# A change to a kernel

A Trainium2 kernel in raw Bass. Each change is traced through the code before it is run; then its result is given, and at the end why.

## The inputs

The reference program's inputs, by name, type and shape:

~~~text
x: float32 [16, 512, 128]
adj: float32 [512, 512]
L0_gnn_Wg0: float32 [128, 128]
L0_gnn_bg0: float32 [128]
L0_gnn_Wg1: float32 [128, 128]
L0_gnn_bg1: float32 [128]
L0_gnn_Wih: float32 [4, 512, 128]
L0_gnn_Whh: float32 [4, 512, 128]
L0_gnn_bih: float32 [4, 512]
L0_gnn_bhh: float32 [4, 512]
L1_gnn_alpha_train: float32 [512]
L1_gnn_w: float32 [128, 128]
L1_gnn_d: float32 [128]
L1_gnn_fc_in_w: float32 [128, 128]
L1_gnn_fc_in_b: float32 [128]
L2_gnn_W1: float32 [128, 128]
L2_gnn_b1: float32 [128]
L2_gnn_W2: float32 [128, 128]
L2_gnn_b2: float32 [128]
L3_gnn_W_lin: float32 [128, 128]
L3_gnn_W_val: float32 [128, 128]
L3_gnn_a: float32 [4, 32]
L3_gnn_W_out: float32 [128, 128]
L3_gnn_src: int32 [256]
L3_gnn_dst: int32 [256]
~~~

## The kernel

This version passes the check below. Parts that the changes do not touch are left out, as marked.

~~~python
from contextlib import ExitStack
import concourse.bass as bass
import numpy as np
from concourse import mybir
F32 = mybir.dt.float32
I32 = mybir.dt.int32
ALU = mybir.AluOpType
ACT = mybir.ActivationFunctionType
AX = mybir.AxisListType
ds = bass.ds
P = 128
N = 512
C = N // P
B = 16
D = 128
TINY = 1e-30
HOUSE = N - 2
class Link:
    def __init__(self, eng, sem, lag=0):
        self.eng, self.sem, self.lag, self.n = eng, sem, lag, 0
    def __call__(self, ins):
        self.n += 1
        ins.then_inc(self.sem, 1)
        if self.n > self.lag:
            self.eng.wait_ge(self.sem, self.n - self.lag)
    def start(self, ins):
        self.n += 1
        ins.then_inc(self.sem, 1)
    def wait(self, back=0):
        self.eng.wait_ge(self.sem, self.n - back)
    def flush(self):
        self.eng.wait_ge(self.sem, self.n)
    def now(self, ins):
        self.n += 1
        ins.then_inc(self.sem, 1)
        self.flush()
    def restart(self):
        self.eng.sem_clear(self.sem)
        self.n = 0
def magnitude(dve, out, x):
    return dve.scalar_tensor_tensor(out=out, in0=x, scalar=-1.0, in1=x, op0=ALU.mult, op1=ALU.max)
def take(eng, sem, n=1):
    eng.wait_ge(sem, n)
    eng.sem_inc(sem, -n)
def allocators(nc, ctx):
    def sb(name, shape, dt=F32):
        return ctx.enter_context(nc.sbuf_tensor(name, shape, dt))
    def ps(name, shape, dt=F32):
        return ctx.enter_context(nc.psum_tensor(name, shape, dt))
    def sem(name):
        return ctx.enter_context(nc.semaphore(name))
    return sb, ps, sem
def laplacian(nc, k, adj):
    with ExitStack() as ctx:
        sb, ps, sem = allocators(nc, ctx)
        sums = sb("sums", [P, 8, C])
        dsel = sb("dsel", [P, C, P])
        dinv_row = ps("dinv_row", [P, N])
        turned = ps("turned", [P, 2, N])
# ... lines 60 to 64 left out
        root_ready = sem("root_ready")
        diag_ready = sem("diag_ready")
        row_ready = sem("row_ready")
        dve_link = sem("lap_dve_link")
# ... lines 69 to 74 left out
        def _(pool):
            link = Link(pool, pool_link)
            link(pool.memset(k.ones[:], 1.0))
            pool.affine_select(out=k.ident[:], in_=k.ones[:], compare_op=ALU.is_equal, fill=0.0, base=0,
                               pattern=[[-1, P]], channel_multiplier=1).then_inc(consts, 1)
            pool.iota(k.iota[:], pattern=[[1, N]], base=0, channel_multiplier=0,
                      allow_small_or_imprecise_dtypes=True).then_inc(consts, 1)
            pool.iota(k.node[:], pattern=[[P, C]], base=0, channel_multiplier=1,
                      allow_small_or_imprecise_dtypes=True).then_inc(consts, 1)
        @block.tensor
        def _(pe):
# ... lines 86 to 95 left out
            for c in range(C):
                last = pe.matmul(dinv_row[:, c * P:(c + 1) * P], k.ones[:], dsel[:, c, :], start=True, stop=True)
            last.then_inc(row_ready, 1)
        @block.scalar
        def _(act):
            act.wait_ge(deg_ready, 1)
            act.activation(sums[:, 5, :], sums[:, 4, :], ACT.Sqrt).then_inc(root_ready, 1)
        @block.vector
        def _(dve):
            link = Link(dve, dve_link)
            rows, cols, diag, good, deg, root, inv, tmp = (sums[:, i, :] for i in range(8))
            dve.wait_ge(adj_loaded, 16)
            dve.wait_ge(consts, 3)
            link(dve.tensor_reduce(rows, k.adj[:], AX.X, ALU.add))
            for c in range(C):
                link(dve.tensor_tensor(dsel[:, c, :], k.adj[:, c, c * P:(c + 1) * P], k.ident[:], ALU.mult))
            link(dve.tensor_reduce(diag, dsel[:], AX.X, ALU.add))
# ... lines 113 to 116 left out
            link(dve.tensor_reduce(cols, k.adj_t[:], AX.X, ALU.add))
            link(dve.tensor_tensor(deg, rows, cols, ALU.add))
            link(dve.tensor_tensor(deg, deg, diag, ALU.subtract))
            link(dve.tensor_scalar(good, deg, 0.0, None, ALU.is_gt))
            link(dve.tensor_tensor(deg, deg, good, ALU.mult))
            link(dve.tensor_tensor(deg, deg, good, ALU.subtract))
            dve.tensor_scalar(deg, deg, 1.0, None, ALU.add).then_inc(deg_ready, 1)
            dve.wait_ge(root_ready, 1)
            link(dve.reciprocal(inv, root))
            link(dve.tensor_tensor(inv, inv, deg, ALU.mult))
            link(dve.tensor_tensor(root, root, inv, ALU.add))
            link(dve.tensor_scalar(root, root, 0.5, None, ALU.mult))
            link(dve.reciprocal(inv, root))
# ... lines 130 to 135 left out
            dve.wait_ge(row_ready, 1)
# ... lines 137 to 143 left out
NB = 32
def tridiagonal(nc, k):
    with ExitStack() as ctx:
        sb, ps, sem = allocators(nc, ctx)
        BF16 = mybir.dt.bfloat16
        PARTS = 3
        A = sb("A", [P, C, N])
# ... lines 151 to 158 left out
        xx_sum = sb("xx_sum", [P, 2])
# ... lines 160 to 163 left out
        prod = sb("prod_vw", [P, C, 2 * NB])
        corr = sb("corr", [P, C])
        prod2 = sb("prod2_vw", [P, C, 2 * NB])
        corr2 = sb("corr2", [P, C])
        ae = sb("ae", [P, C])
        ax = sb("ax", [P, C])
        side = sb("side", [P, C])
        te = sb("te", [P, C])
        masks = sb("masks", [P, 2, C])
        v_low = sb("v_low", [P, C])
# ... lines 174 to 176 left out
        root = sb("root", [P, 1])
        tiny = sb("tiny", [P, 1])
        sc = sb("sc", [P, 12])
        vw_t = sb("vw_t", [2 * NB, N])
        wv_t = sb("wv_t", [2 * NB, N])
        change = ps("change", [P, C, N])
        row_e = ps("row_e", [P, 2 * NB])
        coef = ps("coef", [P, 2 * NB])
        product = ps("product", [P, C, PARTS])
        totals = ps("totals", [P, 4])
        square, alpha, s, pv = (totals[:, i:i + 1] for i in range(4))
# ... lines 188 to 190 left out
        row_ready = sem("row_ready2")
        x_ready = sem("x_ready")
        coef_ready = sem("coef_ready")
        xx_ready = sem("xx_ready")
        sums_ready = sem("sums_ready")
        root_ready = sem("root_ready2")
        parts_ready = sem("parts_ready")
        product_ready = sem("product_ready")
        tau_ready = sem("tau_ready")
# ... lines 200 to 205 left out
        dve_link = sem("tri_dve_link")
# ... lines 207 to 209 left out
        sgn, q, nb, half, tau, tau2, hk, nv1, g = (sc[:, i:i + 1] for i in range(9))
        def panels(eng, panel):
            for c0 in range(C):
                whole = P // NB - (c0 == C - 1)
                with eng.Fori(0, whole) as i:
                    panel(c0, i * NB + c0 * P, NB)
            panel(C - 1, N - NB, HOUSE - (N - NB))
        def flat(ap):
            return ap.rearrange("p c o -> p (c o)")
        @block.gpsimd
        def _(pool):
            link = Link(pool, pool_link)
# ... lines 222 to 226 left out
            for t, value in ((k.refl, 0.0), (k.tau, 0.0), (k.off, 0.0), (tiny, TINY)):
                pool.memset(t[:], value).then_inc(set_up, 1)
        @block.tensor
        def _(pe):
            def panel(c0, base, steps):
                o = c0 * P
                take(pe, panel_clear)
                near = range(c0, min(c0 + 2, C))
                with pe.Fori(0, steps) as _:
                    take(pe, grown, 2)
                    take(pe, x_ready)
# ... lines 238 to 246 stand in the diff
                    last.then_inc(row_ready, 1)
                    take(pe, parts_ready)
                    for r in range(c0, C):
                        for c in range(c0, C):
                            for i in range(PARTS):
                                last = pe.matmul(product[:, r, :], parts[:, i, c, r * P:(r + 1) * P], x_parts[:, c, :],
                                                 start=(c == c0 and i == 0), stop=(c == C - 1 and i == PARTS - 1))
                    last.then_inc(product_ready, 1)
                    take(pe, pp_ready)
                    pe.matmul(totals[:, 2:4], k.ones[:], pp_sum[:], start=True, stop=True).then_inc(dot_ready, 1)
# ... lines 257 to 267 left out
            for c in range(C):
                pe.matmul(change[:, 0, c * P:(c + 1) * P], k.ones[:], first[:, c, 0:P], start=True, stop=True)
            pe.matmul(change[:, 1, 0:P], k.ones[:], first[:, 0, P:2 * P], start=True, stop=True).then_inc(set_up, 1)
        @block.scalar
        def _(act):
            link = Link(act, act_link)
            act.wait_ge(set_up, 5)
            def panel(c0, base, steps):
                v = xezv[:, 3, c0:C]
                with act.Fori(0, steps) as j:
                    row = base + j
                    take(act, sums_ready)
                    act.activation(root[:], square, ACT.Sqrt, bias=tiny[:]).then_inc(root_ready, 1)
                    take(act, tau_ready)
                    link(act.copy(wv[:, c0:C, ds(j + NB, 1)], v.unsqueeze(2)))
                    link(act.copy(vw[:, c0:C, ds(j, 1)], v.unsqueeze(2)))
                    link(act.activation(k.off[:, ds(row, 1)], nb, ACT.Copy, scale=-1.0))
                    link(act.copy(k.tau[:, ds(row, 1)], tau))
                    link(act.copy(k.refl[:, c0:C, ds(row, 1)], v.unsqueeze(2)))
                    act.nop().then_inc(v_spread, 1)
                    link.restart()
# ... lines 289 to 292 left out
        def _(dve):
            link = Link(dve, dve_link)
            dve.wait_ge(set_up, 5)
            link(dve.tensor_scalar(A[:], k.neg[:], -1.0, None, ALU.mult))
            link(dve.memset(xezv[:], 0.0))
            link.restart()
            def panel(c0, base, steps):
# ... lines 300 to 302 left out
                low, lower = (masks[:, i, c0:C] for i in range(2))
                live = vw[:, c0:C, :]
                a, a_rest = A[:, c0:C, o:N], rest[:, c0:C, o:N]
                a_parts = [parts[:, i, c0:C, o:N] for i in range(PARTS)]
                def wide(ap):
                    return ap.unsqueeze(1).broadcast_to([P, n, 2 * NB])
                link.start(dve.memset(vw[:], 0.0))
                link.start(dve.memset(wv[:], 0.0))
                link.start(dve.tensor_copy(e, flat(first[:, c0:C, ds(base, 1)])))
                link.start(dve.tensor_tensor(x, flat(A[:, c0:C, ds(base, 1)]), flat(below[:, c0:C, ds(base, 1)]), ALU.mult))
                link(dve.tensor_copy(a_parts[0], a))
                dve.nop().then_inc(grown, 2)
                dve.nop().then_inc(x_ready, 1)
                link(dve.tensor_tensor(a_rest, a, a_parts[0], ALU.subtract))
                link(dve.tensor_copy(a_parts[1], a_rest))
                link(dve.tensor_tensor(a_parts[2], a_rest, a_parts[1], ALU.subtract))
                dve.nop().then_inc(panel_clear, 1)
                link.restart()
                def step(j):
                    row = base + j
                    link.start(dve.tensor_tensor(xx[:, :, c0:C], xezv[:, 0:2, c0:C],
                                                 xezv[:, 0:1, c0:C].broadcast_to([P, 2, n]), ALU.mult))
                    link.start(dve.tensor_copy(x_parts[:, c0:C, 0], x))
                    link.wait(1)
                    dve.tensor_reduce(xx_sum[:], xx[:, :, c0:C], AX.X, ALU.add).then_inc(xx_ready, 1)
                    link.wait()
                    link(dve.tensor_tensor(x_rest[:, c0:C], x, x_parts[:, c0:C, 0], ALU.subtract))
                    link.start(dve.tensor_copy(x_parts[:, c0:C, 1], x_rest[:, c0:C]))
                    link.start(dve.tensor_copy(low, flat(below[:, c0:C, ds(row, 1)])))
# ... lines 332 to 372 stand in the diff
                    link(dve.tensor_tensor(p[:, c0:C], ax[:, c0:C], side[:, c0:C], ALU.add))
                    link(dve.tensor_tensor(pp[:, :, c0:C], xezv[:, 2:4, c0:C],
                                           p[:, c0:C].unsqueeze(1).broadcast_to([P, 2, n]), ALU.mult))
                    dve.tensor_reduce(pp_sum[:], pp[:, :, c0:C], AX.X, ALU.add).then_inc(pp_ready, 1)
                    link.start(dve.scalar_tensor_tensor(out=side[:, c0:C], in0=p[:, c0:C], scalar=tau, in1=lower,
                                                        op0=ALU.mult, op1=ALU.mult))
                    link.start(dve.scalar_tensor_tensor(out=tp[:, c0:C], in0=p[:, c0:C], scalar=tau, in1=low,
                                                        op0=ALU.mult, op1=ALU.mult))
                    link.wait(1)
                    link.start(dve.scalar_tensor_tensor(out=base_x[:, c0:C], in0=side[:, c0:C], scalar=nv1, in1=ae[:, c0:C],
                                                        op0=ALU.mult, op1=ALU.add))
                    link(dve.tensor_copy(e, flat(first[:, c0:C, ds(row + 1, 1)])))
                    take(dve, v_spread)
                    take(dve, dot_ready)
                    link.start(dve.tensor_tensor(hk, pv, tau2, ALU.mult))
                    link.start(dve.scalar_tensor_tensor(out=x, in0=v_low[:, c0:C], scalar=s, in1=base_x[:, c0:C],
                                                        op0=ALU.mult, op1=ALU.add))
                    link.wait(1)
                    for t, col in ((wv, j), (vw, j + NB)):
                        dve.scalar_tensor_tensor(out=flat(t[:, c0:C, ds(col, 1)]), in0=v, scalar=hk,
# ... lines 393 to 401 stand in the diff
                dve.tensor_copy(vw_t[:, o:N], change[0:2 * NB, 0, o:N]).then_inc(sides_ready, 1)
                take(dve, change_ready)
                link(dve.tensor_tensor(a, a, change[:, c0:C, o:N], ALU.subtract))
                link.restart()
            panels(dve, panel)
            for c in range(C):
                link(dve.tensor_tensor(first[:, c, 0:P], A[:, c, c * P:(c + 1) * P], k.ident[:], ALU.mult))
            link(dve.tensor_scalar(first[:, 0, P:2 * P], k.ident[:], A[:, C - 1, N - 2:N - 1], None, ALU.mult))
            dve.nop().then_inc(set_up, 1)
# ... lines 411 to 417 stand in the diff
def eigenvalues(nc, k):
    L = C * CUTS
    H = N // 2
    BF16 = mybir.dt.bfloat16
    EXPONENT, TOP = 0x7F800000, 0x7F000000
    with ExitStack() as ctx:
        sb, ps, sem = allocators(nc, ctx)
        rows = sb("rows2", [P, 2, H])
        off2 = sb("off2", [P, 2, H])
        span = sb("span", [P, N])
        bound = sb("bound", [P, 1])
        width = sb("width", [P, 1])
        steps = sb("steps", [P, CUTS])
        cut = sb("cut", [P, C, CUTS])
        term = sb("term", [P, 2, L])
        size2 = sb("size2", [P, 2, 2, L], I32)
        size = sb("size", [P, 2, L], I32)
        poly = sb("poly", [P, 2, 2, BLOCK + 2, L])
        prod = sb("prod", [P, 2, 2, BLOCK, L])
        sign = sb("signs", [P, 2, 2, BLOCK, L], BF16)
        identb = sb("identb", [P, P], BF16)
# ... lines 439 to 448 stand in the diff
        prod_free = sem("prod_free")
        sign_full = sem("sign_full")
# ... lines 451 to 456 stand in the diff
        flat = cut[:].rearrange("p g j -> p (g j)")
# ... lines 458 to 464 stand in the diff
                    pool.tensor_tensor(prod[:, b], poly[:, b, :, 1:BLOCK + 1, :], poly[:, b, :, 2:BLOCK + 2, :],
                                       ALU.mult).then_inc(prod_full, 1)
                    pool.drain().then_inc(poly_free, 1)
# ... lines 468 to 474 stand in the diff
                    act.activation(sign[:, b], prod[:, b], ACT.Sign).then_inc(sign_full, 1)
                    act.drain().then_inc(prod_free, 1)
        @block.tensor
# ... lines 478 to 484 stand in the diff
                    for b in range(2):
                        take(pe, sign_full)
                        for way in range(2):
                            last = pe.matmul(total[:], identb[:], sign[:, b, way].rearrange("p s l -> p (s l)"),
# ... lines 489 to 494 stand in the diff
            dve.memset(zero[:], 0.0).then_inc(set_up, 1)
            dve.tensor_copy(identb[:], k.ident[:]).then_inc(set_up, 1)
            link(dve.tensor_copy(rows[:, 0, :], k.diag[:, 0:H]))
            link(dve.tensor_copy(rows[:, 1, :], k.diag[:, H:N][:, ::-1]))
            link(dve.memset(off2[:], 0.0))
            for way, src in ((0, k.off[:, 0:H - 1]), (1, k.off[:, H:N - 1][:, ::-1])):
                link(dve.scalar_tensor_tensor(out=off2[:, way, 1:H], in0=src, scalar=-1.0, in1=src,
                                              op0=ALU.mult, op1=ALU.mult))
            link(magnitude(dve, span[:], k.diag[:]))
            link(magnitude(dve, k.work[:], k.off[:]))
            link(dve.tensor_tensor(span[:], span[:], k.work[:], ALU.add))
# ... lines 506 to 525 stand in the diff
                with dve.Fori(0, H // BLOCK // 2) as i:
                    for b in range(2):
                        for s in range(BLOCK):
                            row = i * (2 * BLOCK) + (b * BLOCK + s)
                            for way in range(2):
                                pair(dve.scalar_tensor_tensor(out=term[:, way, :], in0=flat, scalar=rows[:, way, ds(row, 1)],
                                                              in1=poly[:, b, way, s + 1, :], op0=ALU.subtract, op1=ALU.mult))
                            for way in range(2):
                                pair(dve.scalar_tensor_tensor(out=poly[:, b, way, s + 2, :], in0=poly[:, b, way, s, :],
                                                              scalar=off2[:, way, ds(row, 1)], in1=term[:, way, :],
                                                              op0=ALU.mult, op1=ALU.subtract))
                        pair.flush()
                        dve.nop().then_inc(poly_full, 1)
                        newest = poly[:, b, :, BLOCK:BLOCK + 2, :]
                        pair.now(dve.tensor_scalar(size2[:], newest.bitcast(I32), EXPONENT, None, ALU.bitwise_and))
                        pair.now(dve.tensor_tensor(size[:], size2[:, :, 0, :], size2[:, :, 1, :], ALU.max))
                        pair.now(dve.tensor_scalar(size[:], size[:], -1.0, float(TOP), ALU.mult, ALU.add))
                        take(dve, poly_free)
                        pair.now(dve.tensor_tensor(poly[:, 1 - b, :, 0:2, :], newest,
                                                   size[:].bitcast(F32).unsqueeze(2).broadcast_to([P, 2, 2, L]), ALU.mult))
                    pair.restart()
                p0, p1, r0, r1 = (poly[:, 0, way, s, :] for way in range(2) for s in range(2))
                e = k.off[:, H - 1:H]
# ... lines 549 to 552 left out
                link(dve.tensor_tensor(m[0], m[0], m[1], ALU.subtract))
                for j, y in ((0, m[0]), (1, r0), (2, p1), (3, r1)):
                    link(dve.tensor_scalar(m[j], y, 0.0, 2.0, ALU.is_ge, ALU.mult))
                    link(dve.tensor_scalar(m[j], m[j], -1.0, None, ALU.add))
                link(dve.tensor_tensor(m[0], m[0], m[2], ALU.mult))
                link(dve.tensor_tensor(m[0], m[0], m[3], ALU.subtract))
                link(dve.tensor_tensor(m[0], m[0], m[1], ALU.mult))
                take(dve, total_ready)
# ... lines 561 to 566 stand in the diff
                link(dve.scalar_tensor_tensor(out=k.lam[:], in0=moved[:], scalar=width[:], in1=k.lam[:],
                                              op0=ALU.mult, op1=ALU.add))
                link.restart()
            link(dve.tensor_scalar(width[:], width[:], 0.5, None, ALU.mult))
            link(dve.tensor_scalar(k.lam[:], k.lam[:], width[:], None, ALU.add))
def vectors(nc, k):
    with ExitStack() as ctx:
        sb, _, sem = allocators(nc, ctx)
# ... lines 575 to 583 left out
        root = sb("vroot", [P, C])
        s = sb("s", [P, 24, C])
        one = sb("one", [P, 16])
        root_ready = sem("vroot_ready")
# ... lines 588 to 590 left out
        dve_link = sem("vec_dve_link")
# ... lines 592 to 597 left out
        def _(act):
            act.wait_ge(norm_ready, 1)
            act.activation(root[:], norm[:], ACT.Sqrt).then_inc(root_ready, 1)
        @block.vector
        def _(dve):
            link = Link(dve, dve_link)
# ... lines 604 to 608 left out
            lam_all = k.lam[:].unsqueeze(1).broadcast_to([P, N, C])
            link(dve.tensor_tensor(piv[:, :, 0, :], k.diag[:].unsqueeze(2).broadcast_to([P, N, C]), lam_all, ALU.subtract))
            link(dve.tensor_tensor(piv[:, :, 1, :], k.diag[:, ::-1].unsqueeze(2).broadcast_to([P, N, C]), lam_all,
                                   ALU.subtract))
            link.restart()
            per = 7
            with dve.Fori(0, (N - 1) // per) as i:
                for j in range(per):
                    row = i * per + (j + 1)
                    link(dve.reciprocal(rec[:].rearrange("p t g -> p (t g)"),
                                        piv[:, ds(i * per + j, 1), :, :].rearrange("p o t g -> p (o t g)")))
                    for way in range(2):
                        here = piv[:, ds(row, 1), way, :].rearrange("p o g -> p (o g)")
                        dve.scalar_tensor_tensor(out=here, in0=rec[:, way, :], scalar=sq[:, ds(row, 1), way],
                                                 in1=here, op0=ALU.mult, op1=ALU.add).then_inc(dve_link, 1)
                        link.n += 1
                    link.flush()
                link.restart()
            top = piv[:, :, 0, :].rearrange("p k g -> p g k")
            bottom = piv[:, ::-1, 1, :].rearrange("p k g -> p g k")
            diag = k.diag[:].unsqueeze(1).broadcast_to([P, C, N])
            offs = k.off[:].unsqueeze(1).broadcast_to([P, C, N])
            link(dve.tensor_tensor(gam[:], top, bottom, ALU.add))
            link(dve.tensor_tensor(gam[:], gam[:], diag, ALU.subtract))
            for g in range(C):
                link(dve.tensor_scalar(gam[:, g, :], gam[:, g, :], k.lam[:, g:g + 1], None, ALU.add))
            link(magnitude(dve, gam[:], gam[:]))
            link(dve.tensor_reduce(low[:], gam[:], AX.X, ALU.min))
            for g in range(C):
                link(dve.tensor_scalar(mask[:, g, :], gam[:, g, :], low[:, g:g + 1], None, ALU.is_le))
# ... lines 639 to 643 left out
            link(dve.reciprocal(both, both))
            link(dve.scalar_tensor_tensor(out=up[:], in0=top, scalar=-1.0, in1=offs, op0=ALU.mult, op1=ALU.mult))
            link(dve.memset(down[:, :, 0:1], 0.0))
            link(dve.scalar_tensor_tensor(out=down[:, :, 1:N], in0=bottom[:, :, 1:N], scalar=-1.0,
                                          in1=k.off[:, 0:N - 1].unsqueeze(1).broadcast_to([P, C, N - 1]),
# ... lines 649 to 653 left out
            link(dve.tensor_tensor(k.vec[:], k.vec[:], mask[:], ALU.subtract))
            link(dve.tensor_tensor(gam[:], k.vec[:], k.vec[:], ALU.mult))
            dve.tensor_reduce(norm[:], gam[:], AX.X, ALU.add).then_inc(norm_ready, 1)
            dve.tensor_copy(one[:, 0:1], k.lam[:, C - 1:C]).then_inc(top_ready, 1)
            dve.wait_ge(root_ready, 1)
            link(dve.reciprocal(norm[:], root[:]))
            dve.wait_ge(tops_ready, 1)
            tol, se, ae = one[:, 2:3], one[:, 3:4], one[:, 4:5]
            link(dve.tensor_scalar(tol, one[:, 1:2], 1.0, 8.0 * 2.0 ** -24, ALU.add, ALU.mult))
            a, b, c, d, big, want, sign, c128, c384, t1, t2 = (s[:, j, :] for j in range(11))
            def join(m, c):
                link(dve.tensor_scalar(se, k.off[:, m - 1:m], 0.0, 2.0, ALU.is_ge, ALU.mult))
                link(dve.tensor_scalar(se, se, -1.0, None, ALU.add))
                link(dve.tensor_tensor(ae, se, k.off[:, m - 1:m], ALU.mult))
# ... lines 668 to 671 left out
                link(dve.tensor_tensor(d, a, b, ALU.subtract))
            def signs(out, x, factor=1.0):
                link(dve.tensor_scalar(out, x, 0.0, 2.0 * factor, ALU.is_ge, ALU.mult))
# ... lines 675 to 680 left out
            for m in SPLITS:
                join(m, c)
                link(magnitude(dve, d, d))
                link(dve.tensor_scalar(d, d, ae, 2.0 ** 0.5, ALU.mult, ALU.mult))
# ... lines 685 to 689 left out
                if m == N // 2:
                    link(magnitude(dve, t1, c))
                    link(dve.tensor_scalar(t1, t1, ae, 2.0 / N ** 0.5, ALU.mult, ALU.mult))
                    link(dve.tensor_scalar(t1, t1, tol, None, ALU.is_le))
                    link(dve.tensor_scalar(t2, k.lam[:], k.diag[:, m:m + 1], None, ALU.subtract))
                    link(magnitude(dve, t2, t2))
                    link(dve.tensor_scalar(one[:, 5:6], ae, 2.0, None, ALU.mult))
# ... lines 697 to 703 left out
                link(dve.tensor_tensor(want, want, sign, ALU.subtract))
# ... lines 705 to 709 left out
def back_transform(nc, k):
    LEVELS = 7
    with ExitStack() as ctx:
        sb, ps, sem = allocators(nc, ctx)
# ... lines 714 to 721 left out
        area = ps("area", [P, 4, N])
# ... lines 723 to 725 left out
        dve_link = sem("bt_dve_link")
        block = ctx.enter_context(nc.Block())
        @block.gpsimd
        def _(pool):
            pool.affine_select(out=upper[:], in_=k.ones[:], compare_op=ALU.is_gt, fill=0.0, base=0,
# ... lines 731 to 777 left out
        def _(dve):
# ... lines 779 to 784 left out
            chain = Link(dve, dve_link)
            for c in range(C):
                chain(dve.tensor_tensor(junk[:, c, :], k.tau[:, c * P:(c + 1) * P], k.ident[:], ALU.mult))
# ... lines 788 to 803 left out
            for j in range(1, LEVELS):
# ... lines 805 to 809 left out
                flat = inv[:].rearrange("p b m -> p (b m)")
# ... lines 811 to 828 left out
def load(nc, k, ins):
    with ExitStack() as ctx:
        sb, ps, sem = allocators(nc, ctx)
# ... lines 832 to 834 left out
        square = sb("square", [P, 4, D])
# ... lines 836 to 859 left out
        def _(pool):
# ... lines 861 to 867 left out
            pool.dma_start(k.alpha[:], ins["L1_gnn_alpha_train"].rearrange("(o n) -> o n", o=1)
                           .broadcast_to([P, N])).then_inc(vec, 16)
            for i, name in enumerate(("L3_gnn_src", "L3_gnn_dst")):
                pool.dma_start(k.edge_row[:, i, :], ins[name].rearrange("(o e) -> o e", o=1)
                               .broadcast_to([P, E])).then_inc(vec, 16)
            pool.wait_ge(vec, 16 * 12)
            pool.nop().then_inc(pool_link, 1)
# ... lines 875 to 900 left out
def graph_conv(nc, k):
    with ExitStack() as ctx:
        sb, ps, sem = allocators(nc, ctx)
# ... lines 904 to 984 left out
def lstms(nc, k):
    with ExitStack() as ctx:
        sb, ps, sem = allocators(nc, ctx)
# ... lines 988 to 999 left out
        dve_link = sem("lstm_dve_link")
# ... lines 1001 to 1006 left out
        def _(pe):
            for s, nb, nw in plan:
# ... lines 1009 to 1027 left out
                for slot in range(2):
                    take(pe, state_ready[slot])
                    pe.nop().then_inc(state_ready[slot], 1)
        @block.scalar
        def _(act):
            for slot in range(2):
                act.nop().then_inc(gates_read[slot], 1)
# ... lines 1035 to 1053 left out
        def _(dve):
            link = Link(dve, dve_link)
            for slot in range(2):
                dve.nop().then_inc(state_ready[slot], 1)
# ... lines 1058 to 1081 left out
def add_turned(nc, k):
    with ExitStack() as ctx:
        _, ps, sem = allocators(nc, ctx)
# ... lines 1085 to 1103 left out
def layer_norm(nc, k, tag, out=None):
    R = C * B
    with ExitStack() as ctx:
        sb, _, sem = allocators(nc, ctx)
        mean = sb("mean" + tag, [P, R])
        var = sb("var" + tag, [P, R])
        root = sb("root" + tag, [P, R])
# ... lines 1111 to 1114 left out
        root_ready = sem("root_ready" + tag)
        stored = sem("stored" + tag)
        dve_link = sem("ln_dve" + tag)
        block = ctx.enter_context(nc.Block())
        @block.scalar
        def _(act):
# ... lines 1121 to 1124 left out
            act.activation(root[:], var[:], ACT.Sqrt).then_inc(root_ready, 1)
        @block.vector
        def _(dve):
            link = Link(dve, dve_link)
            per = lambda t, c: t[:, c * B:(c + 1) * B]
            for c in range(C):
                link(dve.tensor_reduce(per(mean, c), k.x[:, c], AX.X, ALU.add))
                link(dve.tensor_scalar(per(mean, c), per(mean, c), 1.0 / D, None, ALU.mult))
                dve.tensor_tensor(k.x[:, c], k.x[:, c], per(mean, c).unsqueeze(2).broadcast_to([P, B, D]),
                                  ALU.subtract).then_inc(centred, 1)
# ... lines 1135 to 1138 left out
            dve.wait_ge(root_ready, 1)
# ... lines 1140 to 1144 left out
        def _(sp):
            if out is not None:
                for c in range(C):
                    sp.wait_ge(dve_link, 3 * C + 2 + c)
                    sp.dma_start(out[:, c * P:(c + 1) * P, :].rearrange("b p d -> p b d"), k.x[:, c]).then_inc(stored, 16)
                sp.wait_ge(stored, 16 * C)
def turn_x(nc, k):
    with ExitStack() as ctx:
        _, ps, sem = allocators(nc, ctx)
# ... lines 1154 to 1177 left out
def diffusion(nc, k):
    dt = 1.0 / STEPS
    from math import comb
    with ExitStack() as ctx:
        sb, ps, sem = allocators(nc, ctx)
        S = sb("S", [P, C, N])
        half = sb("half", [P, N])
# ... lines 1185 to 1197 left out
        dve_link = sem("df_dve")
# ... lines 1199 to 1260 left out
        def _(act):
            act.activation(half[:], k.alpha[:], ACT.Sigmoid).then_inc(sig, 1)
# ... lines 1263 to 1276 left out
        def _(pe):
            pe.wait_ge(dve_link, ready[1])
            pe.matmul(bank[:, 0, 0:D], k.sq_t[:, 0, :], scaled[:], start=True, stop=True).then_inc(pe_done, 1)
            for j in range(2, STEPS + 1):
                pe.wait_ge(dve_link, ready[j])
                pe.matmul(bank[:, j % 2, 0:D], W[:], power[:, j - 1, :], start=True, stop=True).then_inc(pe_done, 1)
            pe.wait_ge(dve_link, ready[STEPS + 2])
# ... lines 1284 to 1288 left out
            pe.wait_ge(dve_link, ready[STEPS + 3])
            def job(i, src, j, wait=True, last_round=False):
                nt, g = j % C, j // C
                if wait:
# ... lines 1293 to 1304 left out
            for j in range(16):
                job(STEPS, None, j, wait=(j >= 8))
# ... lines 1307 to 1312 left out
            for j in range(16):
                if j < 8:
                    job(0, 1, j, last_round=True)
                else:
                    take(pe, free[0])
                    job(0, 1, j, wait=False, last_round=True)
def spectral(nc, k):
    with ExitStack() as ctx:
        sb, ps, sem = allocators(nc, ctx)
# ... lines 1322 to 1398 left out
E = 256
HEADS = 4
EC = E // P
def attention(nc, k):
    DH = D // HEADS
    with ExitStack() as ctx:
        sb, ps, sem = allocators(nc, ctx)
# ... lines 1406 to 1418 left out
        pair = sb("pair", [P, 2, 2, E])
# ... lines 1420 to 1434 left out
        dve_link = sem("at_link")
# ... lines 1436 to 1537 left out
        def _(dve):
# ... lines 1539 to 1570 left out
            dve.nop().then_inc(to_act, 1)
# ... lines 1572 to 1583 left out
            for b in range(0, B, 2):
                theirs()
                flat = lrelu[:, b:b + 2, :].rearrange("p b e -> p (b e)")
# ... lines 1587 to 1611 left out
            dve.nop().then_inc(to_act, 1)
# ... lines 1613 to 1640 left out
        sb, _, sem = allocators(nc, ctx)
        k = Kept()
        k.ones = sb("ones", [P, P])
        k.ident = sb("ident", [P, P])
        k.iota = sb("iota", [P, N])
        k.node = sb("node", [P, C])
# ... lines 1647 to 1655 left out
            k.tau = sb("tau", [P, N])
# ... lines 1657 to 1659 left out
            k.lam = sb("lam", [P, C])
# ... lines 1661 to 1665 left out
        sb, _, sem = allocators(nc, ctx)
# ... lines 1667 to 1673 left out
        k.alpha = sb("alpha", [P, N])
# ... lines 1675 to 1692 left out
def kernel(**inputs):
# ... lines 1694 to 1699 left out
    for name in inputs:
        a = _np.ascontiguousarray(inputs[name])
        arrays[name + "_dram"] = a
        ins[name] = nc.dram_tensor(name + "_dram", a.shape, _mybir.dt.from_np(a.dtype), kind="ExternalInput").ap()
# ... lines 1704 to 1707 left out
~~~

## The check

Each version is built for the chip and then run in the instruction-level simulator with its race detector on. The run must end, and the outputs must be finite and agree with the reference within bounds. A version can fail by a data race, a semaphore race, a deadlock, NaN or inf, wrong values, a read of memory that it has not written, or a refusal by the build. The simulator fills memory that was never written with NaN and refuses most reads of bytes that still belong to an earlier tile. The race detector takes semaphore waits and drains, with what follows from them, as order. Queue order serves between TensorE's matmuls and transposes, except in the row-tile case below; on another engine it does not order a compute instruction's write after an earlier compute instruction's read, whatever the distance. It also counts as data races, when nothing orders them, two engines on one PSUM bank and 32-partition quadrant, reads included; two matmuls from different row tiles of one tiling mode into one bank and quadrant; and two Pool instructions in which different Q7 cores both read or both write the same 16 partitions, the cores being counted from each operand's start partition. A wait on an engine's compute instruction covers its earlier compute instructions. Most reads of SBUF or PSUM bytes last written under another tensor's name are refused, padding included.

## Change 1, to the kernel above

~~~diff
--- before.py
+++ after.py
@@ -238,9 +238,11 @@
                     for c in range(c0, C):
                         last = pe.matmul(coef[:], xezv[:, 0, c:c + 1].broadcast_to([P, P]), wv[:, c, :],
                                          start=(c == c0), stop=(c == C - 1))
+                        if c == min(c0 + 1, C - 1):
+                            take(pe, xx_ready)
+                            pe.matmul(totals[:, 0:2], k.ones[:], xx_sum[:], start=True, stop=True)\
+                                .then_inc(sums_ready, 1)
                     last.then_inc(coef_ready, 1)
-                    take(pe, xx_ready)
-                    pe.matmul(totals[:, 0:2], k.ones[:], xx_sum[:], start=True, stop=True).then_inc(sums_ready, 1)
                     for c in near:
                         last = pe.matmul(row_e[:], xezv[:, 1, c:c + 1].broadcast_to([P, P]), wv[:, c, :],
                                          start=(c == c0), stop=(c == near[-1]))
@@ -332,41 +334,43 @@
                     link.start(dve.tensor_copy(lower, flat(below[:, c0:C, ds(row + 1, 1)])))
                     link.wait(2)
                     dve.tensor_tensor(x_parts[:, c0:C, 2], x_rest[:, c0:C], x_parts[:, c0:C, 1], ALU.subtract)                        .then_inc(parts_ready, 1)
+                    take(dve, root_ready)
+                    link.start(dve.tensor_scalar(sgn, alpha, 0.0, 0.5, ALU.is_ge, ALU.subtract))
+                    link(dve.reciprocal(q, root[:]))
+                    link.start(dve.tensor_scalar(q, q, square, root[:], ALU.mult, ALU.add))
                     take(dve, coef_ready)
                     link.start(dve.tensor_tensor(prod2[:, c0:C, :], live, wide(coef[:]), ALU.mult))
-                    take(dve, root_ready)
-                    link.start(dve.tensor_scalar(sgn, alpha, 0.0, 0.5, ALU.is_ge, ALU.subtract))
-                    link.start(dve.reciprocal(q, root[:]))
-                    link.wait(2)
-                    link.start(dve.tensor_reduce(corr2[:, c0:C], prod2[:, c0:C, :], AX.X, ALU.add))
-                    link.wait(1)
-                    link.start(dve.tensor_scalar(q, q, square, root[:], ALU.mult, ALU.add))
-                    take(dve, row_ready)
-                    link.start(dve.tensor_tensor(prod[:, c0:C, :], live, wide(row_e[:]), ALU.mult))
                     link.wait(1)
                     link.start(dve.tensor_tensor(nb, q, sgn, ALU.mult))
                     link.wait(1)
-                    link.start(dve.tensor_reduce(corr[:, c0:C], prod[:, c0:C, :], AX.X, ALU.add))
+                    link.start(dve.tensor_reduce(corr2[:, c0:C], prod2[:, c0:C, :], AX.X, ALU.add))
                     link.wait(1)
                     link.start(dve.tensor_scalar(half, alpha, nb, square, ALU.mult, ALU.add))
                     link.start(dve.scalar_tensor_tensor(out=v, in0=e, scalar=nb, in1=x, op0=ALU.mult, op1=ALU.add))
-                    link.wait(2)
-                    link.start(dve.tensor_tensor(ae[:, c0:C], flat(A[:, c0:C, ds(row + 1, 1)]), corr[:, c0:C], ALU.subtract))
+                    take(dve, row_ready)
+                    link.start(dve.tensor_tensor(prod[:, c0:C, :], live, wide(row_e[:]), ALU.mult))
                     link.wait(2)
                     link.start(dve.tensor_scalar(half, half, TINY, None, ALU.max))
                     link.start(dve.tensor_scalar(nv1, alpha, nb, -1.0, ALU.add, ALU.mult))
                     link.wait(2)
+                    link.start(dve.tensor_reduce(corr[:, c0:C], prod[:, c0:C, :], AX.X, ALU.add))
+                    link.wait(2)
+                    link.start(dve.reciprocal(tau, half))
+                    link.start(dve.tensor_tensor(v_low[:, c0:C], v, lower, ALU.mult))
+                    link.wait(2)
+                    link.start(dve.tensor_tensor(ae[:, c0:C], flat(A[:, c0:C, ds(row + 1, 1)]), corr[:, c0:C], ALU.subtract))
+                    link.wait(2)
+                    link.start(dve.scalar_tensor_tensor(out=tau2, in0=tau, scalar=-0.5, in1=tau, op0=ALU.mult, op1=ALU.mult))
+                    link.start(dve.tensor_scalar(te[:, c0:C], e, tau, None, ALU.mult))
+                    link.wait(2)
                     link.start(dve.scalar_tensor_tensor(out=side[:, c0:C], in0=ae[:, c0:C], scalar=nb, in1=corr2[:, c0:C],
                                                         op0=ALU.mult, op1=ALU.subtract))
-                    link.wait(2)
-                    link.start(dve.reciprocal(tau, half))
+                    link.wait(1)
+                    dve.nop().then_inc(tau_ready, 1)
+                    link.start(dve.scalar_tensor_tensor(out=g, in0=tau2, scalar=2.0, in1=nv1, op0=ALU.mult, op1=ALU.mult))
+                    link.wait(1)
                     link.start(dve.tensor_tensor(ae[:, c0:C], ae[:, c0:C], lower, ALU.mult))
-                    link.start(dve.tensor_tensor(v_low[:, c0:C], v, lower, ALU.mult))
-                    link.wait(2)
-                    link.start(dve.scalar_tensor_tensor(out=tau2, in0=tau, scalar=-0.5, in1=tau, op0=ALU.mult, op1=ALU.mult))
-                    link(dve.tensor_scalar(te[:, c0:C], e, tau, None, ALU.mult))
-                    dve.nop().then_inc(tau_ready, 1)
-                    link(dve.scalar_tensor_tensor(out=g, in0=tau2, scalar=2.0, in1=nv1, op0=ALU.mult, op1=ALU.mult))
+                    link.wait(1)
                     link(dve.scalar_tensor_tensor(out=z, in0=v, scalar=g, in1=te[:, c0:C], op0=ALU.mult, op1=ALU.subtract))
                     take(dve, product_ready)
                     link(dve.tensor_reduce(ax[:, c0:C], product[:, c0:C, :], AX.X, ALU.add))
@@ -393,9 +397,10 @@
                                                  in1=tp[:, c0:C], op0=ALU.mult, op1=ALU.add).then_inc(grown, 1)
                     link.wait()
                     dve.nop().then_inc(x_ready, 1)
-                with dve.Fori(0, steps // 2) as j:
-                    step(j * 2)
-                    step(j * 2 + 1)
+                unroll = 4 if steps % 4 == 0 else 2
+                with dve.Fori(0, steps // unroll) as j:
+                    for u in range(unroll):
+                        step(j * unroll + u)
                     link.restart()
                 take(dve, x_ready)
                 take(dve, turned_ready)
@@ -411,7 +416,7 @@
             dve.wait_ge(set_up, 7)
             link(dve.tensor_copy(k.diag[:], change[:, 0, :]))
             link(dve.tensor_copy(k.off[:, N - 2:N - 1], change[:, 1, P - 1:P]))
-ROUNDS = 7
+ROUNDS = 4
 CUTS = 15
 BLOCK = 8
 SPLITS = (N // 32, N // 16, N // 8, N // 4, N // 2)
@@ -439,10 +444,15 @@
         zero = sb("zero", [P, BLOCK * L], BF16)
         count = sb("count", [P, L])
         need = sb("need", [P, C])
+        need_row = sb("need_row", [P, N])
+        number = sb("number", [P, L])
+        whole = sb("whole", [P, 1])
+        passed = sb("passed", [P, 2, N])
         meet = sb("meet", [P, 4, L])
         fewer = sb("fewer", [P, C, CUTS])
         moved = sb("moved", [P, C])
         total = ps("total", [P, BLOCK * L])
+        all_passed = ps("all_passed", [P, C])
         poly_full = sem("poly_full")
         poly_free = sem("poly_free")
         prod_full = sem("prod_full")
@@ -451,6 +461,8 @@
         sign_free = sem("sign_free")
         total_clear = sem("total_clear")
         total_ready = sem("total_ready")
+        passed_ready = sem("passed_ready")
+        all_passed_ready = sem("all_passed_ready")
         set_up = sem("eig_set_up")
         dve_link = sem("eig_dve_link")
         block = ctx.enter_context(nc.Block())
@@ -458,7 +470,7 @@
         @block.gpsimd
         def _(pool):
             pool.nop().then_inc(poly_free, 2)
-            with pool.Fori(0, ROUNDS * H // BLOCK // 2) as _:
+            with pool.Fori(0, (1 + ROUNDS) * H // BLOCK // 2) as _:
                 for b in range(2):
                     take(pool, poly_full)
                     take(pool, prod_free)
@@ -468,7 +480,7 @@
         @block.scalar
         def _(act):
             act.nop().then_inc(prod_free, 2)
-            with act.Fori(0, ROUNDS * H // BLOCK // 2) as _:
+            with act.Fori(0, (1 + ROUNDS) * H // BLOCK // 2) as _:
                 for b in range(2):
                     take(act, prod_full)
                     take(act, sign_free)
@@ -478,7 +490,7 @@
         def _(pe):
             pe.nop().then_inc(sign_free, 2)
             pe.wait_ge(set_up, 2)
-            with pe.Fori(0, ROUNDS) as _:
+            def sweep():
                 take(pe, total_clear)
                 pe.matmul(total[:], identb[:], zero[:], start=True, stop=True, skip_group_check=True)
                 with pe.Fori(0, H // BLOCK // 2) as _:
@@ -489,6 +501,15 @@
                                              start=False, stop=True, skip_group_check=True)
                         last.then_inc(sign_free, 1)
                 pe.drain().then_inc(total_ready, 1)
+            sweep()
+            take(pe, passed_ready)
+            for g in range(C):
+                for h in range(2):
+                    last = pe.matmul(all_passed[:, g:g + 1], passed[:, h, g * P:(g + 1) * P], k.ones[:, 0:1],
+                                     start=(h == 0), stop=(h == 1))
+            last.then_inc(all_passed_ready, 1)
+            with pe.Fori(0, ROUNDS) as _:
+                sweep()
         @block.vector
         def _(dve):
             link = Link(dve, dve_link)
@@ -506,20 +527,21 @@
             link(dve.tensor_tensor(span[:, 1:N], span[:, 1:N], k.work[:, 0:N - 1], ALU.add))
             link(dve.tensor_reduce(bound[:], span[:], AX.X, ALU.max))
             link(dve.tensor_scalar(bound[:], bound[:], TINY, None, ALU.add))
-            link(dve.tensor_scalar(width[:], bound[:], 2.002, None, ALU.mult))
+            link(dve.tensor_scalar(width[:], bound[:], 2.002 / (P * L + 1), None, ALU.mult))
             link(dve.memset(k.lam[:], 0.0))
             link(dve.tensor_scalar(bound[:], bound[:], -1.0007, None, ALU.mult))
             link(dve.tensor_scalar(k.lam[:], k.lam[:], bound[:], None, ALU.add))
             link(dve.tensor_scalar(need[:], k.node[:], -2.0, float(N), ALU.mult, ALU.add))
+            link(dve.tensor_scalar(need_row[:], k.iota[:], -2.0, float(N), ALU.mult, ALU.add))
+            link(dve.memset(passed[:], 0.0))
+            link(dve.tensor_scalar(whole[:], k.node[:, 0:1], float(L), None, ALU.mult))
+            link(dve.tensor_scalar(number[:], k.iota[:, 1:L + 1], whole[:], None, ALU.add))
+            link(dve.tensor_scalar(flat, number[:], width[:], bound[:], ALU.mult, ALU.add))
             dve.nop().then_inc(total_clear, 1)
             take(dve, poly_free)
             link.restart()
             pair = Link(dve, dve_link, lag=1)
-            with dve.Fori(0, ROUNDS) as _:
-                link(dve.tensor_scalar(width[:], width[:], 1.0 / (CUTS + 1), None, ALU.mult))
-                link(dve.tensor_scalar(steps[:], k.iota[:, 1:CUTS + 1], width[:], None, ALU.mult))
-                link(dve.tensor_tensor(cut[:], steps[:].unsqueeze(1).broadcast_to([P, C, CUTS]),
-                                       k.lam[:].unsqueeze(2).broadcast_to([P, C, CUTS]), ALU.add))
+            def sweep():
                 link(dve.memset(poly[:, 0, :, 0, :], 0.0))
                 link(dve.memset(poly[:, 0, :, 1, :], 1.0))
                 link.restart()
@@ -561,6 +583,24 @@
                 link(dve.tensor_reduce(count[:], total[:].rearrange("p (s l) -> p l s", l=L), AX.X, ALU.add))
                 dve.nop().then_inc(total_clear, 1)
                 link(dve.tensor_tensor(count[:], count[:], m[0], ALU.add))
+            sweep()
+            link.restart()
+            for l in range(L):
+                pair(dve.scalar_tensor_tensor(out=passed[:, l % 2, :], in0=need_row[:], scalar=count[:, l:l + 1],
+                                              in1=passed[:, l % 2, :], op0=ALU.is_le, op1=ALU.add))
+            pair.flush()
+            dve.nop().then_inc(passed_ready, 1)
+            take(dve, all_passed_ready)
+            pair.now(dve.scalar_tensor_tensor(out=k.lam[:], in0=all_passed[:], scalar=width[:], in1=k.lam[:],
+                                              op0=ALU.mult, op1=ALU.add))
+            pair.restart()
+            with dve.Fori(0, ROUNDS) as _:
+                link(dve.tensor_scalar(width[:], width[:], 1.0 / (CUTS + 1), None, ALU.mult))
+                link(dve.tensor_scalar(steps[:], k.iota[:, 1:CUTS + 1], width[:], None, ALU.mult))
+                link(dve.tensor_tensor(cut[:], steps[:].unsqueeze(1).broadcast_to([P, C, CUTS]),
+                                       k.lam[:].unsqueeze(2).broadcast_to([P, C, CUTS]), ALU.add))
+                link.restart()
+                sweep()
                 link(dve.tensor_tensor(fewer[:], count[:].rearrange("p (g j) -> p g j", g=C),
                                        need[:].unsqueeze(2).broadcast_to([P, C, CUTS]), ALU.is_ge))
                 link(dve.tensor_reduce(moved[:], fewer[:], AX.X, ALU.add))
~~~

### Trace

1. Hunks in order.
- PE step: the `totals[:, 0:2]` matmul and its `take(pe, xx_ready)` move inside the `coef` accumulation loop, after `c == min(c0 + 1, C - 1)`.
- DVE step: the block from `root_ready` to `z` is reordered, with new `link.wait` distances. It touches `q, sgn, nb, half, nv1, tau, tau2, g, prod, prod2, corr, corr2, ae, side, te, v_low, v`.
- DVE panel: unroll becomes 4 or 2.
- `ROUNDS` goes 7 to 4. New SBUF: `need_row`, `number`, `whole`, `passed`. New PSUM: `all_passed`. New semaphores: `passed_ready`, `all_passed_ready`.
- Pool and ACT trip counts become `(1 + ROUNDS) * H // BLOCK // 2`.
- PE and DVE: `sweep()` runs once up front, then inside the rounds. A first sweep uses 128*60 cuts, then `passed`, then a `k.lam` update.

2. Does a `start=True` on `totals` in the middle of the `coef` group clear `coef`'s bits? The Trainium skill, on PSUM, says `first_mm` clears the whole 2 KiB bank, so this turns on whether the two share one. In the old code PE wrote `totals` and `row_e` right after `coef_ready`, while DVE read `coef` with nothing ordering them. The detector would have reported a shared bank, so `coef` and `totals` are in different banks. `totals` and `row_e` separate likewise, since ACT read `square` during `row_e`. Sizes also fit: `change` takes 4 banks and the four small tensors one each, 8 in all.

3. Can the moved take block? DVE raises `xx_ready` from the `xx_sum` reduce, whose own waits are only on `dve_link`. PE gets there after `take(pe, x_ready)`. At c0=0 the matmul follows c=1; at c0=2 and c0=3 it follows c=3. There `last` is still the `coef` matmul, because the `totals` result is not assigned to it. `coef_ready` therefore lands on the right instruction.
The old `totals` readers (`hk` with `pv`, `x` with `s`) finish before `link.wait()` and the `x_ready` nop. ACT's write of `root` follows `sums_ready`, hence follows this step's `xx_ready`, which covers last step's `root` reads.

4. DVE step by count. Before the block: xx, x_parts0, x_rest, x_parts1, low, lower, making n=6.
- sgn(7) and q(8) follow `root_ready`; `link` waits for 8. `alpha` was written by the matmul that let ACT run, so it is ordered. q(9) is multiply-add.
- prod2(10), `wait(1)` gives 9, so nb(11) sees q. `wait(1)` gives 10, so corr2(12) sees prod2. `wait(1)` gives 11, so half(13) and v(14) see nb.
- prod(15) after `row_ready`; `wait(2)` gives 13, so half(16) in place is safe and nv1(17) sees nb.
- `wait(2)` gives 15: corr(18) sees prod. `wait(2)` gives 16: tau(19) sees the clamped half; v_low(20) needs v(14) and lower(6), both complete.
- `wait(2)` gives 18: ae(21) sees corr. `wait(2)` gives 19: tau2(22) and te(23) see tau.
- `wait(2)` gives 21: side(24) sees ae and corr2(12).

5. Then `wait(1)` gives 23, and the nop raises `tau_ready` with v(14), nb(11) and tau(19) complete, which is all ACT copies. ACT then writes columns of `vw` and `wv`. DVE's reads of `live` ended at 15, and PE's reads of `wv` ended before `row_ready`, taken earlier. g(25) sees tau2(22) and nv1(17). `wait(1)` gives 24, so `ae *= lower`(26) does not overtake side's read of the unmultiplied `ae`. `wait(1)` gives 25, so z(27) sees g, and its full wait covers 26 before `base_x` reads `ae`. The values are those of the old order.

6. Does v(14) overwrite something still read? Last step's rank-update instructions read `v` and increment `grown`, not the link. The next step's link waits are on later DVE instructions and cover them. ACT's reads ended before `take(dve, v_spread)`. PE's next write of `totals[:, 2:4]` waits on `pp_ready`, after 17, the last read of `alpha`.

7. Unroll: 32 steps make 8 trips of 4; the last panel has 30, giving 15 trips of 2. One step uses 28 link counts to `ax` and 8 more after it, so 144 before `link.restart()`, below the 192 that `pool.wait_ge(vec, 16 * 12)` already uses. Each step ends in a full `link.wait()`, so the clear is ordered.

8. Trip counts: 5*256//8//2 = 80 for Pool and ACT. PE and DVE run five sweeps of 16, so 80. `total_clear` starts at 1; each sweep takes one and returns one. `poly_free` keeps its balance of 32 takes and 32 returns per sweep, after the single initial take.

9. `link` and `pair` share `dve_link`; do their counts drift? In `sweep`, two memsets then `link.restart()`, then `pair` from 0, with `pair.restart()` ending each trip. The tail uses `link` from 0. After the first sweep `link.restart()` follows a fully waited `link`. The 60 `pair` calls count from 0. At l the instruction l-2 is complete (after call number l, the wait is for l-1), so the in-place `passed[:, l % 2, :]` is safe. `pair.flush()` waits for 60, the `k.lam` update is 61, then clear. In the rounds, width, steps and cut reach 3, then clear, then sweep. No stale count remains.

10. New operands. `whole` = 60p from `node[:, 0:1]`, and `number` = 60p + 1..60, covering 1..7680. `cut` is fully written through `flat`, with two fp32 pointer scalars. `need_row` = 512-2n matches `need`, and `is_le` against `count` equals the old `is_ge`. `passed` is zeroed by memset before its first read. The matmul puts node g*128+m on partition m, column g, as `k.lam` is laid out; sums of at most 7680 ones are exact in fp32. `number*width + bound` and `passed*width + lam` round alike. The top cut is near 1.0010 of the bound. Final resolution is 2.002b/(7681*65536), finer than 2.002b/16^7.

11. `all_passed` and PE's next sweep: `total_clear` is already raised, so PE may write `total` while DVE reads `all_passed`. `total` takes 1920 bytes and `all_passed` 16, which could fit one bank if packed. Step 2 shows that this allocator separates even 256-byte tensors by bank, so neither a collision nor a cleared bit follows. Each `all_passed` group closes before the next starts. The update reads one PSUM tensor, which VectorE permits. SBUF growth is about 6.3 KiB.

12. Nothing found breaks. The riskiest new access is DVE's read of `all_passed` beside PE's next `total` matmul, closed by the separate banks that the old `coef`/`row_e` overlap requires. Next is the in-place `ae`, closed by `link.wait(1)` after g. The forecast is a pass.

Verdict before the run: it passes the check (chance of passing: 88 in 100).

### Result

The version passed the check.

## Why change 1 passed

A near version failed with a data race:

~~~text
RaceCondition: Single-core race (core 0)
READ(sc) without proper synchronization with prior op WRITE(sc) which is DVE instruction #66, but this READ is only synchronized with DVE instructions through #65.
Prior Instruction I-897 : DVE TensorScalarPtr wait:S[tri_dve_link]>=13 out=[dt.float32@sc_set+3:[[12, 128], [1, 1]]] in=[dt.float32@sc_set+3:[[12, 128], [1, 1]], 0.000000000000000000000000000001] op0=AluOpType.max reverse0=False op1=AluOpType.bypass reverse1=False apply_transpose=False is_tensor_scalar_addr=False is_scalar_tensor_tensor=False is_tensor_tensor_scan=False negate_second_output=False  update:S[tri_dve_link]++1
[cut]
~~~

From that version to this one:

~~~diff
--- before.py
+++ after.py
@@ -355,4 +355,5 @@
                     link.wait(2)
                     link.start(dve.tensor_reduce(corr[:, c0:C], prod[:, c0:C, :], AX.X, ALU.add))
+                    link.wait(2)
                     link.start(dve.reciprocal(tau, half))
                     link.start(dve.tensor_tensor(v_low[:, c0:C], v, lower, ALU.mult))
@@ -584,5 +585,5 @@
                 link(dve.tensor_tensor(count[:], count[:], m[0], ALU.add))
             sweep()
-            pair = Link(dve, dve_link, lag=1)
+            link.restart()
             for l in range(L):
                 pair(dve.scalar_tensor_tensor(out=passed[:, l % 2, :], in0=need_row[:], scalar=count[:, l:l + 1],
~~~

The reordered Householder scalar chain is where the near version broke. `link.start` issues without waiting, so each reader depends on the nearest earlier `link.wait(back)`.

Counted from the start of a step, the in-place `dve.tensor_scalar(half, half, TINY, None, ALU.max)` is link instruction 16, `nv1` 17 and the `corr` reduce 18. The `link.wait(2)` after `corr` waits for 16, so `dve.reciprocal(tau, half)` reads a finished `half`.

The near version lacks that one line. It differs in one other place: after the first sweep it makes a new `pair` where this version has `link.restart()`. By the code that is a second fault, since `eig_dve_link` still holds the counts of the sweep's tail, but the message shown is about `tri_dve_link` and does not report it. Its last wait before the reciprocal is the one before `corr`, for 15, one short. The message fits: the prior write is a `max` with 1e-30 on `sc_set+3`, the column of `half`, issued under `tri_dve_link >= 13`, which is the count before 16. The read is synchronized only through #65, and the write is #66. The message as shown does not name the reader, but in the near version only the reciprocal reads `half` between the wait for 15 and the next wait, for 18.

The deciding rule comes from the message, read with the check's terms: on VectorE, a read of what an earlier instruction of the same engine wrote needs a covering wait or an explicit drain between them. The Trainium skill agrees that VectorE's DRAIN does not make a same-engine read-after-write safe. It also measured one intervening op as removing the stale read. Here `nv1` and `corr` intervene, so harm on a chip is not shown (not run).

The trace in hindsight. The forecast was right. Step 4 decided it: "`wait(2)` gives 16: tau(19) sees the clamped half" is exactly the line the near version lacked, and the recount agrees: 16, 17, 18, then 18 - 2 = 16. Step 9 covers the other differing line: "After the first sweep `link.restart()` follows a fully waited `link`". Recounted and agreeing: 36 link counts per step, 144 per trip of four, 80 Pool and ACT trips, 60 `pair` calls with the update as 61.

Steps 2 and 11 rest on an inference, that the old overlaps of `coef`, `totals` and `row_e` prove separate banks; the bank layout is not printed. The pass settles the `all_passed` beside `total` doubt for the checker only. Step 12 ranked that access first and the in-place `ae` next; the near run shows `half` to `tau` was a tight place that it did not name.

To carry over. When a VectorE chain with lagged semaphore waits is reordered, renumber every instruction and check that the wait before each reader reaches its last writer, in-place updates included; adding one instruction between them makes the same `wait(2)` fall at a different place.
